# A change to a kernel

A Trainium2 kernel in raw Bass. Each change is traced through the code before it is run; then its result is given, and at the end why.

## The inputs

The reference program's inputs, by name, type and shape:

~~~text
x: float32 [8, 128, 256]
ctx_2048: float32 [8, 128, 256]
L0_xattn_wq: float32 [256, 2048]
L0_xattn_wk: float32 [256, 512]
L0_xattn_wv: float32 [256, 512]
L0_xattn_wo: float32 [2048, 256]
L0_xattn_wk_ctx: float32 [256, 512]
L0_xattn_wv_ctx: float32 [256, 512]
L0_xattn_q_norm_w: float32 [128]
L0_xattn_k_norm_w: float32 [128]
L0_ffn_gate: float32 [8, 256]
L0_ffn_expert_bias: float32 [8]
L0_ffn_w1: float32 [8, 128, 256]
L0_ffn_w2: float32 [8, 256, 128]
L0_ffn_w3: float32 [8, 128, 256]
L0_ffn_shared_w1: float32 [128, 256]
L0_ffn_shared_w2: float32 [256, 128]
L0_ffn_shared_w3: float32 [128, 256]
~~~

## The kernel

This version passes the check below. Parts that the changes do not touch are left out, as marked.

~~~python
from contextlib import ExitStack
import concourse.bass as bass
from concourse import mybir
ALU = mybir.AluOpType
ACT = mybir.ActivationFunctionType
AX_X = mybir.AxisListType.X
F32 = mybir.dt.float32
BF16 = mybir.dt.bfloat16
FP16 = mybir.dt.float16
P = 128
ROPE_THETA = 10000.0
LN_EPS = 1e-5
# ... lines 13 to 24 left out
def seen(eng, sem, count):
    if isinstance(count, int) and count <= 0:
        return
    eng.wait_ge(sem, count)
# ... lines 29 to 32 left out
def xattn_moe_kernel(nc, x, ctx, wq, wk, wv, wo, wk_ctx, wv_ctx, q_norm_w, k_norm_w,
                     gate, expert_bias, w1, w2, w3, sh_w1, sh_w2, sh_w3, cos, sin_signed, out):
    B, L, D = x.shape
# ... lines 36 to 46 left out
    with ExitStack() as stack:
# ... lines 48 to 51 left out
        x_all = sb("x_all", [P, B, D])
        xn2_all = sb("xn2_all", [P, B, D])
# ... lines 54 to 91 left out
        ln_mv = sb("ln_mv", [P, 2])
        ln_ve = sb("ln_ve", [P, 1])
        ln_r1 = sb("ln_r1", [P, 1])
        ln_rs = sb("ln_rs", [P, 1])
        ln2_st = sb("ln2_st", [P, 6])
        ln2_mv = sb("ln2_mv", [P, 2])
        ln2_ve = sb("ln2_ve", [P, 1])
        ln2_rs = sb("ln2_rs", [P, 1])
        xs = sb("xs", [P, D])
# ... lines 101 to 127 left out
        k_t1 = sb("k_t1", [P, G * P])
        k_t2 = sb("k_t2", [P, G * P])
        k_sum = sb("k_sum", [P, G * P])
# ... lines 131 to 175 left out
        xb_homes = (spare[:, 3072:3584], spare[:, 3584:4096], k_sum[:], k_rot[:])
        xbT_homes = (spare[:, 2048:2560], spare[:, 2560:3072], k_t1[:], k_t2[:], kc_n[:], q_t1[:])
# ... lines 178 to 223 left out
        ln_rstd = sem("ln_rstd")
        ln_xs = sem("ln_xs")
        ln_hi = sem("ln_hi")
        ln_lo = sem("ln_lo")
# ... lines 228 to 245 left out
        k_t12 = sem("k_t12")
        k_added = sem("k_added")
        k_norm = sem("k_norm")
# ... lines 249 to 281 left out
        l2_stat = sem("l2_stat")
        l2_aggr = sem("l2_aggr")
        l2_var = sem("l2_var")
        l2_rstd = sem("l2_rstd")
        l2_done = sem("l2_done")
# ... lines 287 to 322 left out
        def tile_of(k, t):
            n, e = k // E, k % E
            return (xb[k % NB][:, :, t, :], xn2_all[:, n * TT + t, :].rearrange("p (c d) -> p c d", c=DC),
# ... lines 326 to 332 left out
        def _(sp):
            xt = x.rearrange("b l d -> l b d")
            sp.dma_start(x_all[:, 0:1, :], xt[:, 0:1, :]).then_inc(d_x0, 16)
# ... lines 336 to 349 left out
            sp.dma_start(x_all[:, 1:B, :], xt[:, 1:B, :]).then_inc(d_x, 16)
# ... lines 351 to 384 left out
            with sp.Fori(6, B) as b:
                next_ctx(b)
            for k in range(E * NT):
                for scaled in (e_scaled, e_scaled2, e_scaled3):
                    sp.wait_ge(scaled, k + 1)
                seen(sp, e_up, k - NX + 1)
                sp.dma_start_transpose(xbT[k % NX].rearrange("p c (t n) -> p (c t) n", t=TT),
                                       xb[k % NB].rearrange("p c t d -> p (c t d)")).then_inc(d_xbT[k % NX], 16)
            with sp.Fori(0, B // 2) as i:
                sp.wait_ge(y_added, i + 1)
                sp.dma_start(out.rearrange("b l d -> l b d")[:, bass.ds(i * 2, 2), :],
                             x_all[:, bass.ds(i * 2, 2), :]).then_inc(d_out, 16)
            sp.wait_ge(d_out, 16 * (B // 2))
        @block.scalar
        def _(act):
# ... lines 400 to 405 left out
            def ln_high(nb):
                act.wait_ge(ln_xs, nb + 1)
                seen(act, in_turned, nb)
                copy(x_hi[:], xs[:]).then_inc(ln_hi, 1)
# ... lines 410 to 429 left out
            def kc_squares(nb):
                seen(act, kc_mean, nb)
                squares(turn, kc_ss, kc_junk, kc_proj, nb + 1, float(P) ** -0.5, kc_sq)
            def k_squares(nb):
                seen(act, k_mean, nb)
                squares(proj[1], k_ss, k_junk, k_t12, nb + 1, float(P) ** -0.5, k_sq)
            def q_squares(b, g):
                u = G * b + g
                seen(act, q_mean, u - 1)
# ... lines 439 to 442 left out
            def kc_scale(nb):
                act.wait_ge(kc_root, nb + 1)
                seen(act, kc_turned, nb)
# ... lines 446 to 455 left out
            def vc_copy(b):
                act.wait_ge(vc_proj, b + 1)
                seen(act, pv_done, G * b)
                copy(v_hi[:, 0, :], proj[1][:], V_SCALE / CW).then_inc(vc_high, 1)
            def v_copy(b):
                act.wait_ge(v_proj, b + 1)
                seen(act, pv_done, G * b)
                copy(v_hi[:, 1, :], turn[:], V_SCALE / XW).then_inc(v_high, 1)
            def exps(b, g, between=()):
                u = G * b + g
                act.wait_ge(s_bias, u + 1)
                seen(act, p_turned, u)
# ... lines 468 to 518 left out
            def row(b, first, last):
                for g in range(G):
# ... lines 521 to 523 left out
                    if g == 1 and first:
                        ln_high(b + 1)
                    if g or not first:
                        p_copy(u - 1)
                    exps(b, g, (kc_copy, k_copy) if g == 3 and not last else ())
                    if g == 1 and not first and not last:
# ... lines 530 to 534 left out
                    if first and g == 3:
# ... lines 536 to 540 left out
                    if (g or not first) and not (g == 3 and last):
# ... lines 542 to 552 left out
                    if first and g == 1:
                        wo_split(0)
                        wo_split(1)
                    if first and g == 2:
                        wo_split(2)
            row(0, True, False)
            with act.Fori(1, B - 1) as b:
                row(b, False, False)
            row(B - 1, False, True)
            def turned(dst, bank, made, signal, blocks="p e c n -> p (e c n)"):
                act.wait_ge(made, 1)
                copy(dst.rearrange(blocks), bank).then_inc(signal, 1)
            def gate_exp(n):
                act.wait_ge(g_logit, n + 1)
                nc.scalar.activation(flat(r_exp[:, n * TT:(n + 1) * TT, :]), gate_ps[n], ACT.Exp,
                                     scale=-1.0).then_inc(g_exp, 1)
            def e_scale(k):
                act.wait_ge(g_weight, k // E + 1)
                if k >= NB:
                    token_turned(act, k - NB)
                dst, src, w = tile_of(k, 0)
                copy(dst, src, w).then_inc(e_scaled3, 1)
            def e_act(k):
                act.wait_ge(e_up, k + 1)
                if k >= 2:
                    act.wait_ge(e_hid, k - 1)
                nc.scalar.activation(silu_e[:, k % 2, :], up_banks(k)[0], ACT.Silu).then_inc(e_silu, 1)
            o_copy(G * B - 2, G - 2)
            gate_exp(0)
            turned(sh13T[:], turn[:], t_sh13, r_sh13, "p a c n -> p (a c n)")
            xn_copy(2)
            p_copy(G * B - 1)
            o_copy(G * B - 1, G - 1)
            for k in range(LEAD):
                e_scale(k)
            for n in range(NT):
                act.wait_ge(sh_up, n + 1)
                seen(act, sh_hid, n)
                nc.scalar.activation(silu_s, shared_banks(n)[0], ACT.Silu).then_inc(sh_silu, 1)
                if n == 0:
                    xn_copy(3)
                e_act(E * n)
                if n == 0:
                    e_act(1)
                    gate_exp(1)
                for k in range(E * n, E * (n + 1)):
                    if k + 1 < E * (n + 1) and k:
                        e_act(k + 1)
                    if k + LEAD < E * NT:
                        e_scale(k + LEAD)
        @block.gpsimd
        def _(pool):
            nc.gpsimd.memset(ident[:], 0.0)
            nc.gpsimd.memset(ident16[:], 0.0)
            nc.gpsimd.memset(identb[:], 0.0)
            nc.gpsimd.memset(causal[:], 0.0)
            nc.gpsimd.memset(eps_q[:], RMS_EPS * P * (Q_SCALE * K_SCALE) ** 2)
            nc.gpsimd.memset(eps_k[:], RMS_EPS * XW ** 2)
            nc.gpsimd.memset(eps_kc[:], RMS_EPS * CW ** 2)
            nc.gpsimd.memset(eps_ln[:], LN_EPS)
            nc.gpsimd.memset(scale_x[:], X_SCALE)
            nc.gpsimd.memset(scale_w[:], W_SCALE)
            nc.gpsimd.memset(power[:], -0.5).then_inc(c_zero, 1)
            pool.wait_ge(c_zero, 1)
            for m in (ident, ident16, identb):
                nc.gpsimd.affine_select(out=m[:], in_=m[:], compare_op=ALU.not_equal, fill=1.0, base=0,
                                        pattern=[[-1, P]], channel_multiplier=1)
            nc.gpsimd.affine_select(out=causal[:], in_=causal[:], compare_op=ALU.is_ge, fill=MASKED, base=0,
                                    pattern=[[-1, P]], channel_multiplier=1).then_inc(c_ready, 1)
            def rstd(mv, ve, rs, aggr, var, root, count):
                pool.wait_ge(aggr, count)
                nc.gpsimd.tensor_tensor(ve[:], mv[:, 1:2], eps_ln[:], ALU.add).then_inc(var, 1)
                pool.wait_ge(var, count)
                nc.gpsimd.tensor_tensor(rs[:], ve[:], power[:, 0:1], ALU.pow).then_inc(root, 1)
            def inv_rms(ss, me, r, eps, summed, mean, root, count):
                pool.wait_ge(summed, count)
                nc.gpsimd.tensor_tensor(me, ss, eps[:], ALU.add).then_inc(mean, 1)
                pool.wait_ge(mean, count)
                nc.gpsimd.tensor_tensor(r, me, power[:], ALU.pow).then_inc(root, 1)
            def ln_root(nb):
                seen(pool, ln_xs, nb)
# ... lines 634 to 639 stand in the diff
                nc.gpsimd.tensor_tensor(x_lo[:], xs[:], x_hi[:], ALU.subtract).then_inc(ln_lo, 1)
# ... lines 641 to 652 stand in the diff
                seen(pool, k_turned, nb)
                nc.gpsimd.tensor_tensor(k_rot[:].rearrange("p (g d) -> p g d", g=G),
                                        k_sum[:].rearrange("p (g d) -> p g d", g=G),
                                        k_r[:].unsqueeze(2).broadcast_to([P, G, P]), ALU.mult).then_inc(k_norm, 1)
            def q_roots(b, g):
                u = G * b + g
                seen(pool, s_exp, u - 3)
                inv_rms(q_ss[:, g, :], q_me[:, g, :], q_r[:, g, :], eps_q, q_sq, q_mean, q_root, u + 1)
            def q_add(b, g):
                u = G * b + g
                pool.wait_ge(q_t12, u + 1)
                seen(pool, q_turned, u)
                nc.gpsimd.tensor_tensor(q_rot[:], q_t1[:], q_t2[:], ALU.add).then_inc(q_added, 1)
            ln_root(0)
            ln_low(0)
            pool.wait_ge(d_tab, 64)
            HW = P // 2
            for w, c, s in ((kw_sb, k_cos, k_sin), (qw_sb, q_cos, q_sin)):
                nc.gpsimd.tensor_tensor(c[:], cos_sb[:], w[:], ALU.mult)
                nc.gpsimd.tensor_tensor(s[:, 0:HW], sin_sb[:, 0:HW], w[:, HW:P], ALU.mult)
                nc.gpsimd.tensor_tensor(s[:, HW:P], sin_sb[:, HW:P], w[:, 0:HW], ALU.mult).then_inc(c_tab, 1)
            kc_roots(0)
            k_roots(0)
            k_scale(0)
            q_add(0, 0)
            q_roots(0, 0)
            q_add(0, 1)
            q_roots(0, 1)
            nc.gpsimd.memset(lower[:], 1.0).then_inc(c_low0, 1)
            pool.wait_ge(c_low0, 1)
            nc.gpsimd.affine_select(out=lower[:], in_=lower[:], compare_op=ALU.is_gt, fill=0.0, base=0,
                                    pattern=[[1, E], [-1, E]], channel_multiplier=0).then_inc(c_low, 1)
            def row(b, first, last, cast=None):
                for g in range(G):
                    if g == 1 and not last:
                        ln_low(b + 1)
                    if (g in (0, 3) or first) and ahead_of(b, g, 2, last):
# ... lines 690 to 695 stand in the diff
                        if g in (1, 2) and not first:
                            q_add(*ahead_of(b, g, 2, last))
                        if g != 2:
# ... lines 699 to 707 stand in the diff
                    if first and g == 1:
                        pool.wait_ge(d_wo, 16)
                        nc.gpsimd.tensor_tensor(wo32[:, own_wo, :], wo32[:, own_wo, :],
                                                scale_w[:].unsqueeze(2).broadcast_to([P, H // 2, D]),
                                                ALU.mult).then_inc(wo_scaled, 1)
                    if first and g == 3:
                        pool.wait_ge(wo_high, 4)
                        nc.gpsimd.tensor_tensor(wo_lo[:, own_wo, :], wo32[:, own_wo, :], wo_hi[:, own_wo, :],
                                                ALU.subtract).then_inc(wo_low2, 1)
                    if cast:
                        for i in cast_slots[g]:
                            cast(i)
            row(0, True, False)
            cast_slots = ((0,), (1,), (), (2, 3))
            quarter = E // 4
            w2_32 = w1_32[:].rearrange("p e (c h) -> p e c h", c=DC)
            def cast_to(dst, src, loaded, signal):
                def quarter_cast(i):
                    if i == 0:
                        pool.wait_ge(loaded, 16)
                    e = slice(i * quarter, (i + 1) * quarter)
                    nc.gpsimd.tensor_copy(dst[:, e], src[:, e]).then_inc(signal, 1)
                return quarter_cast
# ... lines 731 to 737 stand in the diff
                n, e = k // E, k % E
                pool.wait_ge(g_weight, n + 1)
                if k >= NB:
                    token_turned(pool, k - NB)
                tiles = slice(n * TT + TV, (n + 1) * TT)
                nc.gpsimd.tensor_tensor(xb[k % NB][:, :, TV:TT, :].rearrange("p c t d -> p t c d"),
                                        xn2_all[:, tiles, :].rearrange("p t (c d) -> p t c d", c=DC),
                                        weight[:, tiles, e:e + 1].unsqueeze(3).broadcast_to([P, TT - TV, DC, P]),
                                        ALU.mult).then_inc(e_scaled2, 1)
            for k in range(3):
                e_scale(k)
            l2_root(B - 1)
            for k in range(3, E):
                e_scale(k)
            pool.wait_ge(l2_done, B)
            for k in range(E, E * NT):
                e_scale(k)
        @block.vector
        def _(dve):
            def ln_stats(nb):
                dve.wait_ge(d_x0 if isinstance(nb, int) and nb == 0 else d_x, 16)
                nc.vector.bn_stats(ln_st[:], x_all[:, nb, :]).then_inc(ln_stat, 1)
            def ln_gather(nb):
                nc.vector.bn_aggr(ln_mv[:], ln_st[:]).then_inc(ln_aggr, 1)
            def ln_scale(nb):
                dve.wait_ge(ln_rstd, nb + 1)
                seen(dve, ln_lo, nb)
                nc.vector.tensor_scalar(xs[:], x_all[:, nb, :], ln_mv[:, 0:1], ln_rs[:, 0:1],
                                        ALU.subtract, ALU.mult).then_inc(ln_xs, 1)
            def split_low(src, hi, lo, made):
                dve.wait_ge(w_hi, made)
                nc.vector.scalar_tensor_tensor(out=lo, in0=src, scalar=W_SCALE, in1=hi, op0=ALU.mult,
                                               op1=ALU.subtract).then_inc(w_lo, 1)
            def rotate(bank, t1, t2, c, s, signal):
                v = bank[:].rearrange("p (h d) -> p h d", d=P)
                halves = bank[:].rearrange("p (h s d) -> p h s d", s=2, d=P // 2)
                nc.vector.tensor_tensor(t1[:].rearrange("p (h d) -> p h d", d=P), v,
                                        c[:].unsqueeze(1).broadcast_to([P, 4, P]), ALU.mult)
                nc.vector.tensor_tensor(
                    t2[:].rearrange("p (h s d) -> p h s d", s=2, d=P // 2), halves[:, :, ::-1, :],
                    s[:].rearrange("p (s d) -> p s d", s=2).unsqueeze(1).broadcast_to([P, 4, 2, P // 2]),
                    ALU.mult).then_inc(signal, 1)
            def low(lo, src, scale, hi):
                return nc.vector.scalar_tensor_tensor(out=lo, in0=src, scalar=scale, in1=hi, op0=ALU.mult,
                                                      op1=ALU.subtract)
            def cT_low(nb):
                dve.wait_ge(cT_high, nb)
                low(flat(cT_lo[:]), turn[:, 256:512], C_SCALE, flat(cT_hi[:])).then_inc(cT_ready, 1)
            def wc_split(i):
                src, hi, lo = ((wkc, wkc_hi, wkc_lo), (wvc, wvc_hi[:], wvc_lo[:]))[i]
                dve.wait_ge(wc_high, i + 1)
                low(lo, src[:], W_SCALE, hi).then_inc(wc_low, 1)
            def kc_low(nb):
                dve.wait_ge(kc_high, nb + 1)
                low(kT_lo[:, :, 0, :], turn[:].rearrange("p (g t) -> p g t", g=G), kw_scaled[:],
                    kT_hi[:, :, 0, :]).then_inc(kc_ready, 1)
            def k_low(nb):
                dve.wait_ge(k_high, nb + 1)
                low(kT_lo[:, :, 1, :], proj[0][:].rearrange("p (g t) -> p g t", g=G), K_SCALE,
                    kT_hi[:, :, 1, :]).then_inc(k_ready, 1)
            def q_low(b, g):
                dve.wait_ge(q_high, G * b + g + 1)
                low(qT_lo[:], turn[:], Q_SCALE / XW, qT_hi[:]).then_inc(q_ready, 1)
            def vc_low(b):
                dve.wait_ge(vc_high, b + 1)
                low(v_lo[:, 0, :], proj[1][:], V_SCALE / CW, v_hi[:, 0, :]).then_inc(vc_ready, 1)
            def v_low(b):
                dve.wait_ge(v_high, b + 1)
                low(v_lo[:, 1, :], turn[:], V_SCALE / XW, v_hi[:, 1, :]).then_inc(v_ready, 1)
            def o_low(u, g):
                dve.wait_ge(o_high, u + 1)
                low(oT_lo[:, g, :], o_ps[:], O_SCALE / (P_SCALE * V_SCALE), oT_hi[:, g, :]).then_inc(o_ready, 1)
            def wo_split(i):
                dve.wait_ge(wo_high, i + 1)
                heads = slice(i * quarter_heads, (i + 1) * quarter_heads)
                low(wo_lo[:, heads, :], wo32[:, heads, :], W_SCALE, wo_hi[:, heads, :]).then_inc(wo_low, 1)
            def k_turn(nb):
                dve.wait_ge(k_proj, nb + 1)
                seen(dve, k_added, nb)
                rotate(proj[1], k_t1, k_t2, k_cos, k_sin, k_t12)
            def k_add(nb):
                dve.wait_ge(k_t12, nb + 1)
                seen(dve, k_norm, nb)
                nc.vector.tensor_tensor(k_sum[:], k_t1[:], k_t2[:], ALU.add).then_inc(k_added, 1)
            def q_turn(b, g):
                u = G * b + g
                dve.wait_ge(q_proj, u + 1)
                seen(dve, q_added, u)
                rotate(proj[g % 2], q_t1, q_t2, q_cos, q_sin, q_t12)
# ... lines 827 to 832 stand in the diff
                seen(dve, s_exp, u)
                nc.vector.tensor_tensor(nbias[:], nmax[:], q_r[:, g, :], ALU.mult).then_inc(s_bias, 1)
            def normalise(b, g):
                u = G * b + g
                dve.wait_ge(s_exp, u + 1)
                nc.vector.reciprocal(rden[:], den[:]).then_inc(s_rden, 1)
                dve.wait_ge(s_rden, u + 1)
                for h in range(R):
                    last = nc.vector.tensor_scalar(probs[:, h, :], probs[:, h, :], rden[:, h:h + 1], None, ALU.mult)
                last.then_inc(s_probs, 1)
            def p_low(u):
                for a in range(2):
                    dve.wait_ge(p_high, 2 * u + 1 + a)
                    low(pT_lo[:, a, :], pt_ps[:, a, :], P_SCALE, pT_hi[:, a, :]).then_inc(p_ready, 1)
            def residual(b):
                dve.wait_ge(wo_done, b + 1)
                nc.vector.scalar_tensor_tensor(out=x_all[:, b, :], in0=proj[0][:, 0:D],
                                               scalar=1.0 / (O_SCALE * W_SCALE), in1=x_all[:, b, :], op0=ALU.mult, op1=ALU.add).then_inc(x1_ready, 1)
                dve.wait_ge(d_x, 16)
                dve.wait_ge(x1_ready, b + 1)
                nc.vector.bn_stats(ln2_st[:], x_all[:, b, :]).then_inc(l2_stat, 1)
                dve.wait_ge(d_x, 16)
                dve.wait_ge(l2_stat, b + 1)
# ... lines 856 to 861 stand in the diff
                dve.wait_ge(n_turned[i], 1)
                nc.vector.tensor_copy(xn2T[:, :, i * 2 * P:(i + 1) * 2 * P],
                                      xn2_banks[i].rearrange("p (c t) -> p c t", c=DC)).then_inc(n_ready[i], 1)
            ln_stats(0)
            dve.wait_ge(ln_stat, 1)
            ln_gather(0)
            ln_scale(0)
            split_low(wk32[:], wk_hi[:], wk_lo[:], 1)
            split_low(wq32[:, :, 0:GW], wq_hi[:, :, 0:GW], wq_lo[:, :, 0:GW], 2)
            wc_split(0)
            dve.wait_ge(c_tab, 2)
            k_turn(0)
            k_add(0)
            split_low(wq32[:, :, GW:2 * GW], wq_hi[:, :, GW:2 * GW], wq_lo[:, :, GW:2 * GW], 3)
            q_turn(0, 0)
            dve.wait_ge(c_kw, 1)
            kc_low(0)
            split_low(wq32[:, :, 2 * GW:3 * GW], wq_hi[:, :, 2 * GW:3 * GW], wq_lo[:, :, 2 * GW:3 * GW], 4)
            k_low(0)
            q_low(0, 0)
            q_turn(0, 1)
            split_low(wq32[:, :, 3 * GW:4 * GW], wq_hi[:, :, 3 * GW:4 * GW], wq_lo[:, :, 3 * GW:4 * GW], 5)
            dve.wait_ge(d_x, 16)
# ... lines 885 to 892 stand in the diff
                    if first and g == 0:
# ... lines 894 to 905 stand in the diff
                        ln_stats(b + 1)
                        dve.wait_ge(ln_stat, b + 2)
                    if g == 2 and last:
                        xn_copy(0)
                    if g == 3 and not last:
                        kc_low(b + 1)
                        k_low(b + 1)
                    normalise(b, g)
                    if g == 3 and first:
                        wo_split(1)
                    if g == 2 and not last:
                        k_turn(b + 1)
                    if g == 0 and not last:
                        ln_gather(b + 1)
                    if g == 1 and not first:
                        residual(b - 1)
                    if g == 1 and first:
                        wc_split(1)
                    if g == 1 and not last:
                        cT_low(b + 1)
                    if g == 0:
# ... lines 927 to 934 stand in the diff
            with dve.Fori(1, B - 1) as b:
                row(b, False, False)
            row(B - 1, False, True)
            steps = [0]
            def then_wait(ins):
                steps[0] += 1
                ins.then_inc(g_step, 1)
                dve.wait_ge(g_step, steps[0])
            def router(n, part):
                ts = slice(n * TT, (n + 1) * TT)
                if part == 0:
                    dve.wait_ge(g_exp, n + 1)
                    then_wait(nc.vector.tensor_scalar(r_den[:, ts], r_exp[:, ts], 1.0, None, ALU.add))
                    then_wait(nc.vector.reciprocal(score[:, ts], r_den[:, ts]))
                    then_wait(nc.vector.tensor_tensor(key[:, ts], score[:, ts],
                                                      bias_sb[:].unsqueeze(1).broadcast_to([P, TT, E]), ALU.add))
                if part == 1:
                    rival = key[:, ts].unsqueeze(2).broadcast_to([P, TT, E, E])
                    own = key[:, ts].unsqueeze(3).broadcast_to([P, TT, E, E])
                    nc.vector.tensor_tensor(tied[:, ts], rival, own, ALU.is_equal)
                    then_wait(nc.vector.tensor_tensor(ahead[:, ts], rival, own, ALU.is_gt))
                if part == 2:
                    then_wait(nc.vector.tensor_tensor(tied[:, ts], tied[:, ts],
                                                      lower[:].unsqueeze(1).broadcast_to([P, TT, E, E]), ALU.mult))
                    then_wait(nc.vector.tensor_tensor(ahead[:, ts], ahead[:, ts], tied[:, ts], ALU.add))
                if part == 3:
                    then_wait(nc.vector.tensor_reduce(rank[:, ts], ahead[:, ts], AX_X, ALU.add))
                    nc.vector.scalar_tensor_tensor(out=weight[:, ts], in0=rank[:, ts], scalar=TOP_K - 0.5,
                                                   in1=score[:, ts], op0=ALU.is_lt,
                                                   op1=ALU.mult).then_inc(g_weight, 1)
            def e_scale(k):
                dve.wait_ge(g_weight, k // E + 1)
                if k >= NB:
                    token_turned(dve, k - NB)
                dst, src, w = tile_of(k, 1)
                nc.vector.tensor_scalar(dst, src, w, None, ALU.mult).then_inc(e_scaled, 1)
            def e_hidden(k):
                dve.wait_ge(e_silu, k + 1)
                seen(dve, e_down, k - 1)
                nc.vector.tensor_tensor(hid_e[:, k % 2, :], up_banks(k)[1], silu_e[:, k % 2, :],
                                        ALU.mult).then_inc(e_hid, 1)
            dve.wait_ge(c_low, 1)
            dve.wait_ge(d_sh, 80)
            router(0, 0)
            router(0, 1)
            p_low(G * B - 1)
            router(0, 2)
            router(0, 3)
            o_low(G * B - 1, G - 1)
            e_scale(0)
            e_scale(1)
            residual(B - 1)
            e_scale(2)
            second_norm(B - 1)
            e_scale(3)
            e_scale(4)
            for n in range(NT):
                dve.wait_ge(sh_silu, n + 1)
                nc.vector.tensor_tensor(hid_s, shared_banks(n)[1], silu_s, ALU.mult).then_inc(sh_hid, 1)
                for k in range(E * n, E * (n + 1)):
                    e_hidden(k)
                    if k == 1:
                        router(1, 0)
                    if 1 <= k < 4:
                        router(1, k)
                    if k + LEAD < E * NT:
                        e_scale(k + LEAD)
                dve.wait_ge(e_down, E * (n + 1))
                for i in range(2):
                    rows = slice(n * TT + 2 * i, n * TT + 2 * i + 2)
                    nc.vector.tensor_tensor(x_all[:, rows, :], proj[i][:].rearrange("p (t d) -> p t d", d=D),
                                            x_all[:, rows, :], ALU.add).then_inc(y_added, 1)
        @block.tensor
        def _(pe):
            def project(bank, hi, lo, cols, signal):
                n = 0
                for a, w in ((0, hi), (0, lo), (1, hi)):
                    for c in range(DC):
                        last = nc.tensor.matmul(bank[:], xT[:, a, c, :], w[:, c, cols], start=(n == 0),
                                                stop=(n == 3 * DC - 1))
                        n += 1
                last.then_inc(signal, 1)
            def project_ctx(b, bank, w, hi, lo, signal):
                if isinstance(b, int) and b == 0:
                    terms = ((cT, w),)
                else:
                    terms = ((cT_hi, hi), (cT_hi, lo), (cT_lo, hi))
                for i, (a, w) in enumerate(terms):
                    for c in range(DC):
                        last = nc.tensor.matmul(bank[:], a[:, c, :], w[:, c, :], start=(i == 0 and c == 0),
                                                stop=(i == len(terms) - 1 and c == DC - 1))
                last.then_inc(signal, 1)
            def turn_inputs(nb):
                pe.wait_ge(ln_lo, nb + 1)
                pe.wait_ge(ln_hi, nb + 1)
                pe.wait_ge(d_ctx, 16 * (nb + 1))
                seen(pe, q_ready, G * nb - 1)
                x16 = turn[:, 0:256].bitcast(FP16)
                for a, src in enumerate((x_hi, x_lo)):
                    for c in range(DC):
                        nc.tensor.transpose(x16[:, (a * DC + c) * P:(a * DC + c + 1) * P],
                                            src[:, c * P:(c + 1) * P], ident16[:])
                for c in range(DC):
                    last = nc.tensor.transpose(turn[:, 256 + c * P:256 + (c + 1) * P], ctx_b[:, c * P:(c + 1) * P],
                                               ident[:])
                last.then_inc(in_turned, 1)
            def kc(nb):
                pe.wait_ge(cT_ready, nb + 1)
                seen(pe, q_ready, G * nb)
                if not (isinstance(nb, int) and nb == 0):
                    pe.wait_ge(wc_low, 1)
                project_ctx(nb, turn, wkc, wkc_hi, wkc_lo, kc_proj)
            def kc_turn(nb):
                if isinstance(nb, int) and nb == 0:
                    pe.wait_ge(kc_norm, 1)
                else:
                    pe.wait_ge(q_ready, G * nb + 1)
                for g in range(G):
                    last = nc.tensor.transpose(turn[:, g * P:(g + 1) * P], kc_n[:, g * P:(g + 1) * P], ident[:])
                last.then_inc(kc_turned, 1)
            def k(nb):
                pe.wait_ge(xT_ready, nb + 1)
                seen(pe, q_sq, G * nb)
                project(proj[1], wk_hi, wk_lo, slice(0, G * P), k_proj)
            def k_turn(nb):
                pe.wait_ge(k_norm, nb + 1)
                pe.wait_ge(q_sq, G * nb + 1)
                for g in range(G):
                    last = nc.tensor.transpose(proj[0][:, g * P:(g + 1) * P], k_rot[:, g * P:(g + 1) * P], ident[:])
                last.then_inc(k_turned, 1)
            def q(b, g):
                if g == 0:
                    pe.wait_ge(xT_ready, b + 1)
                    seen(pe, q_sq, G * b - 1)
                    seen(pe, x1_ready, b - 1)
# ... lines 1070 to 1104 left out
            def scores(b, g):
# ... lines 1106 to 1114 left out
                for pair in range(2):
                    seen(pe, (s_exp_half, s_exp)[pair], u)
# ... lines 1117 to 1131 left out
            def turn_probs(b, g):
                u = G * b + g - 1
                pe.wait_ge(s_probs, u + 1)
                seen(pe, p_ready, 2 * u)
# ... lines 1136 to 1140 left out
            def mix(u, g):
                seen(pe, o_ready, u)
# ... lines 1143 to 1187 left out
            def turn_xn2(i, free):
                pe.wait_ge(*free)
                pe.wait_ge(l2_done, 2 * i + 2)
                for c in range(DC):
                    for t in range(2):
                        last = nc.tensor.transpose(xn2_banks[i][:, (2 * c + t) * P:(2 * c + t + 1) * P],
                                                   xn2_all[:, 2 * i + t, c * P:(c + 1) * P], ident[:])
# ... lines 1195 to 1226 left out
            def row(b, first, last):
                for g in range(G):
# ... lines 1229 to 1232 left out
                    if g or not first:
                        turn_probs(b, g)
                    if first and g < 2:
# ... lines 1236 to 1244 left out
                    if g == 0:
                        vc(b)
                        if not first:
# ... lines 1248 to 1251 left out
                    if g == 1:
                        if not first:
# ... lines 1254 to 1269 left out
            with pe.Fori(1, B - 1) as b:
# ... lines 1271 to 1308 left out
            def shared_down(n):
# ... lines 1310 to 1312 left out
                seen(pe, y_added, 2 * n)
# ... lines 1314 to 1362 left out
~~~

## The check

Each version is built for the chip and then run in the instruction-level simulator with its race detector on. The run must end, and the outputs must be finite and agree with the reference within bounds. A version can fail by a data race, a semaphore race, a deadlock, NaN or inf, wrong values, a read of memory that it has not written, or a refusal by the build. The simulator fills memory that was never written with NaN and refuses most reads of bytes that still belong to an earlier tile.

## Change 1, to the kernel above

~~~diff
--- before.py
+++ after.py
@@ -634,6 +634,11 @@
                 rstd(ln_mv, ln_ve, ln_r1, ln_aggr, ln_var, ln_root1, nb + 1)
                 pool.wait_ge(ln_root1, nb + 1)
                 nc.gpsimd.tensor_tensor(ln_rs[:], ln_r1[:], scale_x[:], ALU.mult).then_inc(ln_rstd, 1)
+            def ln_scale(nb):
+                pool.wait_ge(ln_rstd, nb + 1)
+                seen(pool, ln_lo, nb)
+                nc.gpsimd.tensor_scalar(xs[:], x_all[:, nb, :], ln_mv[:, 0:1], ln_rs[:, 0:1],
+                                        ALU.subtract, ALU.mult).then_inc(ln_xs, 1)
             def ln_low(nb):
                 pool.wait_ge(ln_hi, nb + 1)
                 seen(pool, in_turned, nb)
@@ -641,12 +646,20 @@
             def l2_root(b):
                 seen(pool, l2_done, b)
                 rstd(ln2_mv, ln2_ve, ln2_rs, l2_aggr, l2_var, l2_rstd, b + 1)
+            def second_norm(b):
+                pool.wait_ge(l2_rstd, b + 1)
+                nc.gpsimd.tensor_scalar(xn2_all[:, b, :], x_all[:, b, :], ln2_mv[:, 0:1], ln2_rs[:, 0:1],
+                                        ALU.subtract, ALU.mult).then_inc(l2_done, 1)
             def kc_roots(nb):
                 seen(pool, kc_norm, nb)
                 inv_rms(kc_ss[:], kc_me[:], kc_r[:], eps_kc, kc_sq, kc_mean, kc_root, nb + 1)
             def k_roots(nb):
                 seen(pool, k_norm, nb)
                 inv_rms(k_ss[:], k_me[:], k_r[:], eps_k, k_sq, k_mean, k_root, nb + 1)
+            def k_add(nb):
+                pool.wait_ge(k_t12, nb + 1)
+                seen(pool, k_norm, nb)
+                nc.gpsimd.tensor_tensor(k_sum[:], k_t1[:], k_t2[:], ALU.add).then_inc(k_added, 1)
             def k_scale(nb):
                 pool.wait_ge(k_added, nb + 1)
                 pool.wait_ge(k_root, nb + 1)
@@ -690,6 +703,7 @@
                         q_add(*ahead_of(b, g, 2, last))
                     if g == 0 and first:
                         ln_root(b + 1)
+                        ln_scale(b + 1)
                     if g == 2 and not last:
                         kc_roots(b + 1)
                     if ahead_of(b, g, 2, last):
@@ -699,9 +713,12 @@
                             q_roots(*ahead_of(b, g, 2, last))
                     if g == 0 and not first and not last:
                         ln_root(b + 1)
+                        ln_scale(b + 1)
                     if g == 1 and not first:
                         l2_root(b - 1)
+                        second_norm(b - 1)
                     if g == 2 and not last:
+                        k_add(b + 1)
                         k_roots(b + 1)
                         k_scale(b + 1)
                         q_roots(b + 1, 0)
@@ -731,7 +748,7 @@
             row(1, False, False, cast_to(w1_b, w1_32, d_w1, w1_cast))
             row(2, False, False, cast_to(w3_b, w1_32, d_w3, w3_cast))
             row(3, False, False, cast_to(w2_b, w2_32, d_w2, w2_cast))
-            with pool.Fori(4, B - 1) as b:
+            for b in range(4, B - 1):
                 row(b, False, False)
             row(B - 1, False, True)
             def e_scale(k):
@@ -827,6 +844,10 @@
             def scores_max(b, g):
                 u = G * b + g
                 dve.wait_ge(s_done, u + 1)
+                if g == 0:
+                    dve.wait_ge(ln_xs, b + 1)
+                if g == 1:
+                    seen(dve, l2_done, b - 1)
                 nc.vector.tensor_reduce(nmax[:], sc_ps[:], AX_X, ALU.max, negate=True).then_inc(s_max, 1)
                 dve.wait_ge(s_max, u + 1)
                 dve.wait_ge(q_root, u + 1)
@@ -856,6 +877,7 @@
                 nc.vector.bn_aggr(ln2_mv[:], ln2_st[:]).then_inc(l2_aggr, 1)
             def second_norm(b):
                 dve.wait_ge(l2_rstd, b + 1)
+                seen(dve, l2_done, b)
                 nc.vector.tensor_scalar(xn2_all[:, b, :], x_all[:, b, :], ln2_mv[:, 0:1], ln2_rs[:, 0:1],
                                         ALU.subtract, ALU.mult).then_inc(l2_done, 1)
             def xn_copy(i):
@@ -885,8 +907,6 @@
             def row(b, first, last):
                 for g in range(G):
                     u = G * b + g
-                    if g == 1 and first:
-                        ln_scale(b + 1)
                     scores_max(b, g)
                     if g == 3 and first:
                         wo_split(0)
@@ -894,12 +914,8 @@
                         split_low(wv32[:], wv_hi[:], wv_lo[:], G + 2)
                     if ahead_of(b, g, 1, last):
                         q_low(*ahead_of(b, g, 1, last))
-                    if g == 1 and not first and not last:
-                        ln_scale(b + 1)
                     if g or not first:
                         p_low(u - 1)
-                    if g == 2 and not first:
-                        second_norm(b - 1)
                     if ahead_of(b, g, 2, last):
                         q_turn(*ahead_of(b, g, 2, last))
                     if g == 0 and not last:
@@ -927,8 +943,6 @@
                         v_low(b)
                     if g or not first:
                         o_low(u - 1, (g - 1) % G)
-                    if g == 2 and not last:
-                        k_add(b + 1)
                     if g == 0:
                         vc_low(b)
             row(0, True, False)
~~~

### Trace

1. The diff, in order.
 - Pool gains `ln_scale(nb)`: writes `xs`, reads `x_all`, `ln_mv`, `ln_rs`; increments `ln_xs`.
 - Pool gains `second_norm(b)`: writes `xn2_all[:, b]`, reads `x_all[:, b]`, `ln2_mv`, `ln2_rs`; increments `l2_done`.
 - Pool gains `k_add(nb)`: `k_t1`, `k_t2` into `k_sum`; increments `k_added`.
 - Pool `row` calls `ln_scale(b + 1)` at g=0, `second_norm(b - 1)` at g=1, `k_add(b + 1)` at g=2.
 - Pool's `Fori(4, B - 1)` becomes a Python range.
 - DVE `scores_max` gains waits: `ln_xs` at b+1 for g=0, `l2_done` at b-1 for g=1.
 - DVE `second_norm` gains `seen(dve, l2_done, b)`.
 - DVE `row` loses `ln_scale`, `second_norm` and `k_add`.

2. Sizes. `y_added` is incremented 2 times per n, and SP waits up to B // 2. `rows` takes two pairs of tiles per n, so TT = 4. `router(1, ...)` and `gate_exp(1)` give NT = 2, hence B = 8. G = 4 heads groups per row.

3. Are the new Pool operands legal? `xs`, `x_all`, `ln_mv`, `ln_rs`, `ln2_mv`, `xn2_all`, `k_t1`, `k_t2`, `k_sum` come from `sb(...)`, so they are SBUF. The Trainium skill bars GpSimd only from PSUM. The scalars are [P, 1] columns of one dtype. Each Pool input made by Pool is waited for (`ln_rstd`, `l2_rstd`). These operands close.

4. `ln_scale`. Does `ln_xs` keep its order with two producers? DVE makes the first increment in `ln_scale(0)`. Pool's `ln_scale(1)` waits `ln_rstd` 2 and `ln_lo` 1; `ln_lo` 1 follows `ln_hi` 1, which follows `ln_xs` 1. Ordered. Is `x_all[:, 1]` loaded? `ln_aggr` 2 comes after `ln_stats(1)`, which waits `d_x`; Pool waits it through `ln_root`. WAR on `xs`: ACT's read ends in `ln_hi`, and `ln_low` waits for that before `ln_lo`. Closed.

5. WAR on `ln_mv`: DVE `ln_gather(b + 1)` runs at g=0 of row b, after `scores_max(b, 0)` with `dve.wait_ge(ln_xs, b + 1)`. b=0 needs 1, b=1 needs 2 (Pool's `ln_scale(1)` in row 0), b=6 needs 7. Each covers the read by `ln_scale(b)` of `ln_mv`. No later gather exists in row 7. Closed. `ln_rs` is rewritten by Pool after `seen(pool, ln_xs, nb)`.

6. `k_add`. `k_added` 1 is DVE's; Pool's `k_add(1)` waits `k_norm` 1, itself after `k_added` 1. DVE `k_turn(nb)` still has `seen(dve, k_added, nb)`, so `k_t1` and `k_t2` are not overwritten while Pool reads them. `k_sum` was last read by Pool's `k_scale`, covered by `k_norm`. The later aliases `k_sum[:]`, `k_t1[:]` in `xb_homes` and `xbT_homes` are first reused in the tail. `k_add(7)` runs in row 6, and the keys of batch 7 are consumed through `k_added`, `k_norm`, PE and `k_ready` before. Closed on the printed lines.

7. Could the rows deadlock? Row b, g=0: Pool's `ln_root(b + 1)` needs `ln_aggr` b+2, made by DVE at g=0 after `normalise(b, 0)`. DVE there needs `q_root`, which Pool issued earlier. At g=1 Pool issues `q_roots` for (b, 3) before `l2_root(b - 1)`, and `second_norm(b - 1)` needs DVE's `residual(b - 1)` at g=1. DVE at g=1 waits `l2_done` b-1, made in Pool's preceding row. At g=2 `k_add(b + 1)` needs `k_t12` from DVE's `k_turn(b + 1)` at g=2, which does not wait on it. ACT's `ln_high(b + 1)` waits `ln_xs` b+2 at g=1, after Pool's g=0. No cycle shows.

8. `l2_done` counting. Pool increments for b=0..6, each in Pool order with `l2_root(b)` waiting `l2_done` b. DVE's `second_norm(7)` now waits `l2_done` 7 before its own increment. No wait can be met by another increment. Closed.

9. WAR on `ln2_mv`. Previously DVE both wrote it (`bn_aggr`) and read it (`second_norm`). Now Pool's `second_norm(b)` reads `ln2_mv[:, 0:1]` for b=0..6. In the rows, DVE's `residual(b - 1)` stands at g=1 after `scores_max(b, 1)` with `seen(dve, l2_done, b - 1)`. Row 1 needs 0; row 2 needs 1, so the read for batch 0 has ended before batch 1 is written; row 7 needs 6, so batch 5's read is over before batch 6 is written. Closed inside the rows.

10. Does the tail have the same cover? DVE issues `residual(B - 1)` after `e_scale(1)`. Its waits are `wo_done` 8, `d_x`, `x1_ready` 8 and `l2_stat` 8, then `nc.vector.bn_aggr(ln2_mv[:], ln2_st[:])`. None waits `l2_done` 7. The added `seen(dve, l2_done, b)` stands in `second_norm(B - 1)`, two calls later, after the write.

11. Might another chain order Pool's `second_norm(6)` before that write? It is issued at g=1 of Pool's row 7. The last `q_add` and `q_roots`, for (7, 3), precede it at the same g, so `scores_max(7, 3)` on `q_root` 32 proves nothing about it. After it Pool has nothing in row 7 at g=2 or g=3: `k_add` and `k_roots` are under `not last`, and `ahead_of(..., last)` has no group left to give. Then come `e_scale(0..2)`, incrementing `e_scaled2`, which SP awaits to turn expert tiles.

12. What does DVE's tail wait on before `residual(7)`? `c_low`, `d_sh`, `g_exp` 1, its own `g_step`, `p_high`, `o_high`, its own `g_weight`, then `wo_done`. `g_exp` 1 comes from the first four tiles; `turn_xn2(i)` waits `l2_done` 2i+2, so 4 for i=1. ACT's `xn_copy(2)` corresponds to 6. Only i=3 asks for 8, and that includes DVE's own later increment. None reaches 7. `token_turned` is skipped for k below NB, and `xb_homes` has four entries. PE's lines leading to `wo_done` are partly left out; the printed waits show nothing of `l2_done` 7 there.

13. The remaining read, `mv[:, 1:2]` in `l2_root(6)`, was formerly covered because DVE's `second_norm(6)` waited `l2_rstd` 7 before `residual(7)`. That wait went with the removed block, so this read loses its order as well. In time both Pool reads probably finish well before the tail, so the values may be right; an order by semaphores is missing all the same. The Trainium skill's overview page states that engines run in parallel and synchronise only through semaphores.

14. Forecast. The loops, counts and operands close. The place left open is DVE's `bn_aggr` into `ln2_mv` for batch 7 against Pool's reads of it for batch 6, with no wait between them: a data race that a detector should report whatever the timing. The remaining doubt is an unprinted PE wait.

Verdict before the run: it fails with a data race (chance of passing: 14 in 100).

### Result

The version failed with a data race.

~~~text
RaceCondition: Single-core race (core 0)
WRITE(ln2_mv) without proper synchronization with prior op READ(ln2_mv) which is Pool instruction #243, but this WRITE is only synchronized with Pool instructions through #242.
Prior Instruction I-1278 :  PL TensorTensor wait:S[l2_aggr]>=7 out=[dt.float32@ln2_ve_set:[[1, 128], [1, 1]]] in=[dt.float32@ln2_mv_set+1:[[2, 128], [1, 1]], dt.float32@eps_ln_set:[[1, 128], [1, 1]]] op=AluOpType.add  update:S[l2_var]++1
Current Instruction I-1831 : DVE BNStatsAggregate wait:S[l2_stat]>=8 out=[dt.float32@ln2_mv_set:[[2, 128], [1, 2]]] in=[dt.float32@ln2_st_set:[[6, 128], [1, 6]]]  update:S[l2_aggr]++1
~~~

## Trying a fix

Steps 10 and 13 found this: I-1831, waiting `l2_stat` 8, is `bn_aggr` in `residual(7)`; I-1278, waiting `l2_aggr` 7, is Pool's #243, the `mv[:, 1:2]` read in `l2_root(6)`. `l2_done` 7 before the write covers this read and `second_norm(6)`.

~~~diff
--- before.py
+++ after.py
@@ -875,4 +875,5 @@
                 dve.wait_ge(d_x, 16)
                 dve.wait_ge(l2_stat, b + 1)
+                seen(dve, l2_done, b)
                 nc.vector.bn_aggr(ln2_mv[:], ln2_st[:]).then_inc(l2_aggr, 1)
             def second_norm(b):
~~~

`residual(7)` now waits `l2_done` 7, which Pool's `second_norm(6)` raises after both reads of `ln2_mv`. Pool reaches it in row 7 from `l2_aggr` 7 without needing DVE's tail, so no cycle shows. In the rows, `residual(b - 1)` asks for b - 1, which `scores_max(b, 1)` already awaited. The counts stay as they were. A second race hidden in the tail or in left-out PE lines is the remaining risk, and looks small. Chance of passing: 88 in 100.

The patched version passed the check.

The run confirms that the one wait in `residual` removes the reported race and that the check finds no second fault; the patched version was not run on a chip. The patch cures the fault and keeps every move to Pool. It only puts DVE's last `bn_aggr` after Pool's reads of `ln2_mv` for batch 6, an order that the shared buffer needs. In the rows the wait adds nothing, and the later `seen(dve, l2_done, b)` in DVE's `second_norm` is now redundant, so moving it would also do.

## Why change 1 failed

The rule comes from the Trainium skill's architecture page: engines run in parallel and synchronise only through semaphores, and unsynchronised access to the same memory is a real hazard. Before the change, DVE's own `second_norm` calls read `ln2_mv`, and their wait on `l2_rstd` put Pool's read ahead of the next `bn_aggr`. A chip is exposed too, since nothing there holds the write back either; the version was not run there.

The trace in hindsight. The forecast was right, and the cause too. Steps 10 to 13 decided it, and they hold. The message names the read of step 13; the read by `second_norm(6)`, which step 11 looks at, lay open by the same gap, and the patched version closes both with one wait.

Step 12 left a doubt over PE lines behind `wo_done` that are left out; the message settles it, since it finds no order of DVE after that Pool read. The count in the message agrees with step 2's B = 8. Step 13's remark that the reads probably finish early is a guess about timing.

To carry over. When a looped step moves to another engine, check each removed wait against the tail call outside the loop as well: the last overwrite of a shared single buffer must be ordered after its last reader, by a wait or a chain of waits, and the count that the loop rows used may be too low for that.
